# A change to a kernel

A Trainium2 kernel in raw Bass. Each change is traced through the code before it is run; then its result is given, and at the end why.

## The inputs

From the reference program:

~~~python
kernel_name = 'mk_recurrent_d1_jaxref_r8_dc89c3'
~~~

The reference program's inputs, by name, type and shape:

~~~text
L0_attn_x: float32 [8, 512, 128]
L0_attn_Wqkv: float32 [128, 384]
L0_attn_bqkv: float32 [384]
L0_attn_Wg: float32 [128, 341]
L0_attn_bg: float32 [341]
L0_attn_Wu: float32 [128, 341]
L0_attn_bu: float32 [341]
L0_attn_Wd: float32 [341, 128]
L0_attn_bd: float32 [128]
L0_attn_g1: float32 [128]
L0_attn_b1: float32 [128]
L0_attn_g2: float32 [128]
L0_attn_b2: float32 [128]
L0_ffn_cn_w1: float32 [128, 128]
L0_ffn_cn_b1: float32 [128]
L0_ffn_cn_w2: float32 [128, 64]
L0_ffn_cn_b2: float32 [64]
L0_ffn_cn_w3: float32 [64, 32]
L0_ffn_cn_b3: float32 [32]
L0_ffn_cn_w4: float32 [32, 1]
L0_ffn_cn_b4: float32 [1]
L0_ffn_gc_w1: float32 [128, 64]
L0_ffn_gc_b1: float32 [64]
L0_ffn_gc_w2: float32 [64, 32]
L0_ffn_gc_b2: float32 [32]
L0_ffn_gc_w3: float32 [32, 1]
L0_ffn_gc_b3: float32 [1]
L0_ffn_adaptive_range: float32 [1]
~~~

## The kernel

This version passes the check below. Parts that the changes do not touch are left out, as marked.

~~~python
from contextlib import ExitStack
import concourse.bass as bass
from concourse import mybir
F32 = mybir.dt.float32
F32R = mybir.dt.float32r
BF16 = mybir.dt.bfloat16
ALU = mybir.AluOpType
ACT = mybir.ActivationFunctionType
P = 128
BATCHES, SEQ, D = 8, 512, 128
TILES = SEQ // P
NTILE = BATCHES * TILES
HID = 2 * 512 // 3
CHUNKS = -(-HID // P)
CHUNK_ROWS = [min(P, HID - c * P) for c in range(CHUNKS)]
PAIRS = BATCHES // 2
CYCLES = 3
SLOTS = CYCLES * PAIRS
LN_EPS, ATTN_EPS = 1e-5, 1e-6
BASE_COUPLING, W_GLOBAL, W_TOKEN = 0.1, 0.7, 0.3
BLK = D // 4
COLS = ["cn_b1", "cn_b2", "cn_b3", "cn_b4", "range", "gc_b1", "gc_b2", "gc_b3", "g1", "b1"] + \
    [f"bg{c}" for c in range(CHUNKS)] + [f"bu{c}" for c in range(CHUNKS)]
COL = {name: i for i, name in enumerate(COLS)}
SMALL = {"cn_w2": 64, "cn_w3": 64, "cn_w4": 4, "gc_w1": 64, "gc_w2": 32, "gc_w3": P, "eye": P}
SMALL_AT = {n: sum(list(SMALL.values())[:i]) for i, n in enumerate(SMALL)}
def gated_block(nc, x, w_first, w_small, w_ffn, w_down, cols, rows, out):
    x_dram = x.rearrange("b (p t) d -> b p (t d)", t=TILES)
    out_dram = out.rearrange("b (p t) d -> b p (t d)", t=TILES)
    with ExitStack() as ctx:
        def sb(name, shape, dt=F32):
            return ctx.enter_context(nc.sbuf_tensor(name, shape, dt))
        def sem(name):
            return ctx.enter_context(nc.semaphore(name))
# ... lines 35 to 38 left out
        col = sb("col", [P, len(COLS)])
# ... lines 40 to 43 left out
        minus_one = sb("minus_one", [P, 1])
        minus_half = sb("minus_half", [P, TILES])
        half_b4 = sb("half_b4", [P, 1])
        half_gb3 = sb("half_gb3", [P, 1])
        gain = sb("gain", [P, 2])
        bffn = sb("bffn", [P, 2 * CHUNKS])
        eye = small[:, SMALL_AT["eye"]:SMALL_AT["eye"] + P]
        def sm(name, rows_=P):
            return small[0:rows_, SMALL_AT[name]:SMALL_AT[name] + SMALL[name]]
        row_bqkv, row_bd, row_b1 = row[:, 0:384], row[:, 384:512], row[:, 512:640]
        row_g1, row_g2, row_b2 = row[:, 640:768], row[:, 768:896], row[:, 896:1024]
        x_tok = sb("x_tok", [P, BATCHES, TILES, D])
        xn_tok = sb("xn_tok", [P, BATCHES, TILES, D])
# ... lines 57 to 61 left out
        ffn_raw = r_flat[:, 640:640 + 2 * HID]
# ... lines 63 to 68 left out
        q_stage = sb("q_stage", [P, 2, 2, SEQ])
        eq, qf = q_stage[:, 0], q_stage[:, 1]
        h1 = q_stage
        ek, kf = sb("ek", [P, 2, D]), sb("kf", [P, 2, D])
        v1 = sb("v1", [P, 2, D + 1])
        kv_sb = sb("kv_sb", [P, 2, D + 1])
        u1, x1n = sb("u1", [P, 2, TILES, D]), sb("x1n", [P, 2, TILES, D])
        h2, h3 = sb("h2", [P, 2, SEQ]), sb("h3", [P, 2, SEQ // 2])
# ... lines 77 to 91 left out
        rden = sb("rden", [P, BATCHES, TILES])
        sum_hi, sum_lo, ctx_sum = sb("sum_hi", [P, BATCHES]), sb("sum_lo", [P, BATCHES]), sb("ctx_sum", [P, BATCHES])
        gh1, gh2, gt = sb("gh1", [P, BATCHES]), sb("gh2", [P, BATCHES]), sb("gt", [P, BATCHES])
# ... lines 95 to 98 left out
        bank = [ctx.enter_context(nc.psum_tensor(f"bank{i}", [P, SEQ], F32)) for i in range(6)]
        bank67 = ctx.enter_context(nc.psum_tensor("bank67", [P, TILES, SEQ // 2], F32))
        ps_xT, ps_x1T, ps_q, ps_k, ps_kv, ps_num = bank[0], bank[0], bank[2], [bank[3], bank[4], bank[1]], bank[5], bank67
        ps_h1, ps_h2 = [bank[3], bank[4]], [bank[0], bank[2]]
        ps_h3 = [bank[5][:, 0:SEQ // 2], bank67[:, 2, :]]
        ps_gf = bank[5][:, 400:400 + 3 * BATCHES].rearrange("p (a b) -> p a b", a=3)
        ps_bf = bank[5][:, 440:440 + 2 * CHUNKS]
        ps_z = bank67[:, 0, 0:SLOTS * 8].rearrange("p (s n) -> p s n", s=SLOTS)
        ps_gate, ps_up, ps_down = [bank[0], bank[1]], [bank[2], bank[3]], [bank[4], bank[5]]
        x_loaded = [sem(f"x_loaded{b}") for b in range(BATCHES)]
        first_loaded, small_loaded, ffn_loaded = sem("first_loaded"), sem("small_loaded"), sem("ffn_loaded")
        down_loaded, cols_loaded, rows_loaded = sem("down_loaded"), sem("cols_loaded"), sem("rows_loaded")
        first_ready, bias_ready, ffn_ready, bffn_ps, bffn_ready = [
            sem(n) for n in ("first_ready", "bias_ready", "ffn_ready", "bffn_ps", "bffn_ready")]
# ... lines 113 to 117 left out
        xT_ps, xT_hi_ready, xT_lo_ready = sem("xT_ps"), sem("xT_hi_ready"), sem("xT_lo_ready")
        q_ps, eq_ready, qf_ready = sem("q_ps"), sem("eq_ready"), sem("qf_ready")
        k_ps, ek_ready, kf_ready, v_ready, pq_ready = [sem(n) for n in ("k_ps", "ek_ready", "kf_ready", "v_ready", "pq_ready")]
        kv_ps, kv_ready, num_ps, u1_ready = sem("kv_ps"), sem("kv_ready"), sem("num_ps"), sem("u1_ready")
        x1n_ready, x1T_ps, x1_hi_ready, x1_lo_ready, x1g_ready = [
            sem(n) for n in ("x1n_ready", "x1T_ps", "x1_hi_ready", "x1_lo_ready", "x1g_ready")]
        ctx_ready, gf_ps, gf_act, base_ready = sem("ctx_ready"), sem("gf_ps"), sem("gf_act"), sem("base_ready")
# ... lines 125 to 129 left out
        down_ps, u2_ready, un_ready = sem("down_ps"), sem("u2_ready"), sem("un_ready")
# ... lines 131 to 152 left out
        def _(pool):
            steps = [0]
            def link(ins):
                steps[0] += 1
                ins.then_inc(pool_step, 1)
                pool.wait_ge(pool_step, steps[0])
# ... lines 159 to 162 left out
            def norm_x(b):
                link(power(0, b))
                for t in range(TILES):
                    last = pool.tensor_scalar(xn_tok[:, b, t], x_tok[:, b, t], nm[0][:, b, t:t + 1],
                                              rstd[0][:, b, t:t + 1], ALU.add, ALU.mult)
                last.then_inc(xn_ready, 1)
            def rstd_of(i, b):
                link(power(i, b))
                pool.tensor_tensor(nmr[i][:, b], nm[i][:, b], rstd[i][:, b], ALU.mult).then_inc(rstd_ready[i], 1)
            def scale_x1(b):
                pool.wait_ge(x1n_ready, b + 1)
                if b == 0:
                    pool.wait_ge(rows_loaded, 16)
                pool.tensor_tensor(x1g[:, b], x1n[:, b % 2], row_g1.unsqueeze(1).to_broadcast([P, TILES, D]),
                                   ALU.mult).then_inc(x1g_ready, 1)
            def twist_x(b):
                pool.wait_ge(xn_ready, b + 1)
                for to, frm, s in ((0, 2, 1.0), (1, 3, -1.0), (2, 0, -1.0), (3, 1, 1.0)):
                    last = pool.tensor_scalar(tx_tok[:, b, :, to * BLK:(to + 1) * BLK],
                                              xn_tok[:, b, :, frm * BLK:(frm + 1) * BLK], s, 0.0, ALU.mult, ALU.add)
                last.then_inc(tx_ready, 1)
            def s_pair(j):
                pool.wait_ge(r_ready, j + 1)
                n0, n1 = 8 * j, 8 * j + 8
                c0 = cpl[:, j].rearrange("p a t -> p (a t)").unsqueeze(2).to_broadcast([P, 8, D])
                link(pool.tensor_tensor(pq[:, n0:n1, 0], pq[:, n0:n1, 0], c0, ALU.mult))
                pool.tensor_tensor(pq[:, n0:n1, 1], pq[:, n0:n1, 1], pq[:, n0:n1, 0],
                                   ALU.subtract).then_inc(s_ready, 1)
            def ax_pair(j):
                pool.wait_ge(ab_ready, j + 1)
                pool.wait_ge(tx_ready, 2 * j + 2)
                for b in (2 * j, 2 * j + 1):
                    a = ab[:, j, 2, TILES * (b % 2):TILES * (b % 2) + TILES].unsqueeze(2).to_broadcast([P, TILES, D])
                    pool.tensor_tensor(xn_tok[:, b], xn_tok[:, b], a, ALU.mult).then_inc(ax_ready, 1)
            def gate_rows(b):
                pool.wait_ge(g_ready, b + 1)
                pool.tensor_tensor(tx_tok[:, b], xn_tok[:, b], row_g2.unsqueeze(1).to_broadcast([P, TILES, D]),
                                   ALU.mult)
                link(pool.tensor_tensor(xn_tok[:, b], xn_tok[:, b],
                                        row_b2.unsqueeze(1).to_broadcast([P, TILES, D]), ALU.mult))
                pool.tensor_tensor(x_tok[:, b], x_tok[:, b], xn_tok[:, b], ALU.add).then_inc(mn_ready, 1)
            pool.memset(minus_half[:], -0.5).then_inc(pool_const, 1)
            pool.wait_ge(pool_const, 1)
            norm_x(0)
            norm_x(1)
            for b in range(BATCHES + 2):
                if b + 2 < BATCHES:
                    norm_x(b + 2)
                if 1 <= b <= BATCHES:
                    rstd_of(1, b - 1)
                if b < BATCHES:
                    twist_x(b)
                if 2 <= b:
                    scale_x1(b - 2)
            for j in range(PAIRS):
                s_pair(j)
            for j in range(PAIRS):
                ax_pair(j)
            for b in range(BATCHES + 1):
                if b < BATCHES:
# ... lines 223 to 226 left out
        def _(act):
            def hi_x(b):
                act.wait_ge(xT_ps, b + 1)
                if b >= 2:
                    act.wait_ge(k_ps, TILES * (b - 1))
                act.activation(xT_hi[:, b % 2], ps_xT[:], ACT.Identity,
                               accum_out=sum_hi[:, b:b + 1]).then_inc(xT_hi_ready, 1)
            def exp_q(b):
                act.wait_ge(q_ps, b + 1)
                if b >= 2:
                    act.wait_ge(qf_ready, b - 1)
                act.activation(eq[:, b % 2], ps_q[:], ACT.Exp, bias=minus_one[:, 0:1]).then_inc(eq_ready, 1)
            def token_tile(n):
                act.wait_ge(k_ps, n + 1)
                if n >= 2:
                    act.wait_ge(kf_ready, n - 1)
                act.activation(ek[:, n % 2], ps_k[n % 3][:, 0:D], ACT.Exp, bias=minus_one[:, 0:1]).then_inc(ek_ready, 1)
                if n >= 2:
                    act.wait_ge(kv_ps, n - 1)
                act.copy(v1[:, n % 2, 0:D], ps_k[n % 3][:, D:2 * D]).then_inc(v_ready, 1)
                act.copy(pq[:, n].rearrange("p a d -> p (a d)"), ps_k[n % 3][:, 2 * D:4 * D]).then_inc(pq_ready, 1)
            def norm_1(b):
                act.wait_ge(rstd_ready[1], b + 1)
                if b >= 2:
                    act.wait_ge(x1T_ps, b - 1)
                    act.wait_ge(x1g_ready, b - 1)
                for t in range(TILES):
                    last = act.activation(x1n[:, b % 2, t], u1[:, b % 2, t], ACT.Identity,
                                          scale=rstd[1][:, b, t:t + 1], bias=nmr[1][:, b, t:t + 1])
                last.then_inc(x1n_ready, 1)
            def hi_x1(b):
                act.wait_ge(x1T_ps, b + 1)
                act.copy(x1_hi[:, b], ps_x1T[:]).then_inc(x1_hi_ready, 1)
            def gelu_1(s):
                for par in range(2):
                    m = 2 * s + par
                    act.wait_ge(h1_ps, m + 1)
                    if s >= 2:
                        act.wait_ge(h2_ps, s - 1)
                    act.activation(h1[:, s % 2, par], ps_h1[par][:], ACT.Gelu,
                                   bias=col[:, COL["cn_b1"]:COL["cn_b1"] + 1]).then_inc(h1_ready, 1)
            def gelu_2(s):
                act.wait_ge(h2_ps, s + 1)
                if s >= 2:
                    act.wait_ge(h3_ps, s - 1)
                act.activation(h2[:, s % 2], ps_h2[s % 2][:], ACT.Gelu,
                               bias=col[:, COL["cn_b2"]:COL["cn_b2"] + 1]).then_inc(h2_ready, 1)
            def gelu_3(s):
                act.wait_ge(h3_ps, s + 1)
                if s >= 2:
                    act.wait_ge(z_ps, s - 1)
                act.activation(h3[:, s % 2], ps_h3[s % 2], ACT.Gelu,
                               bias=col[:, COL["cn_b3"]:COL["cn_b3"] + 1]).then_inc(h3_ready, 1)
            def tanh_z(s):
                act.wait_ge(z_ps, s + 1)
                act.activation(tt[:, s].rearrange("p par (ch u) -> p u ch par", ch=2),
                               ps_z[:, s].rearrange("p (u ch par) -> p u ch par", u=2, ch=2), ACT.Tanh,
                               bias=half_b4[:, 0:1], scale=0.5).then_inc(tt_ready, 1)
            def silu_o(b):
                act.wait_ge(o_ready, b + 1)
                act.activation(xn_tok[:, b], xn_tok[:, b], ACT.Silu).then_inc(g_ready, 1)
            def silu_gate(n):
                b, c = divmod(n, CHUNKS)
                act.wait_ge(gate_ps, n + 1)
                if n >= 2:
                    act.wait_ge(hid_ready, n - 1)
                if n == 0:
                    act.wait_ge(bffn_ready, 1)
                m = CHUNK_ROWS[c]
                act.activation(sg[n % 2][0:m], ps_gate[n % 2][0:m], ACT.Silu,
                               bias=bffn[0:m, c:c + 1]).then_inc(sg_ready, 1)
            def norm_2(b):
                act.wait_ge(rstd_ready[2], b + 1)
                if b >= 2:
                    act.wait_ge(y_ready, b - 1)
                for t in range(TILES):
                    last = act.activation(un[b % 2][:, t], u2[b % 2][:, t], ACT.Identity,
                                          scale=rstd[2][:, b, t:t + 1], bias=nmr[2][:, b, t:t + 1])
                last.then_inc(un_ready, 1)
            act.wait_ge(consts_ready, 1)
            hi_x(0)
            for b in range(BATCHES + 1):
                if b + 1 < BATCHES:
                    hi_x(b + 1)
                if b < BATCHES:
                    exp_q(b)
                    for t in range(TILES):
                        token_tile(TILES * b + t)
                if 2 <= b:
                    hi_x1(b - 2)
                if b >= 1:
                    norm_1(b - 1)
            act.wait_ge(cols_ready, 1)
            act.wait_ge(gf_ps, 1)
            act.activation(gh1[0:64], ps_gf[0:64, 0], ACT.Gelu, scale=1.0 / SEQ,
                           bias=col[0:64, COL["gc_b1"]:COL["gc_b1"] + 1]).then_inc(gf_act, 1)
            act.wait_ge(gf_ps, 2)
            act.activation(gh2[0:32], ps_gf[0:32, 1], ACT.Gelu,
                           bias=col[0:32, COL["gc_b2"]:COL["gc_b2"] + 1]).then_inc(gf_act, 1)
            act.wait_ge(gf_ps, 3)
            act.activation(gt[:], ps_gf[:, 2], ACT.Tanh, scale=0.5, bias=half_gb3[:, 0:1]).then_inc(gf_act, 1)
            for s in range(SLOTS + 2):
                if s < SLOTS:
                    gelu_1(s)
                if s == 0:
                    hi_x1(BATCHES - 1)
                if 1 <= s <= SLOTS:
                    gelu_3(s - 1)
                if s >= 2:
                    tanh_z(s - 2)
                if s < SLOTS:
                    gelu_2(s)
            for b in range(BATCHES + 2):
                if b < BATCHES:
                    for c in range(CHUNKS):
                        silu_gate(CHUNKS * b + c)
                    silu_o(b)
                if 2 <= b:
                    norm_2(b - 2)
        @block.vector
        def _(dve):
            steps = [0]
# ... lines 349 to 352 left out
            def link(ins):
                mark(ins)
                dve.wait_ge(dve_step, steps[0])
            def stats(i, b, src):
                for t in range(TILES):
                    last = dve.bn_stats(st[i][:, b, t], src[:, t])
# ... lines 359 to 361 left out
                link(last)
                dve.tensor_scalar(nm[i][:, b], mv[i][:, b, :, 0], -1.0, None, ALU.mult).then_inc(mean_ready[i], 1)
            def stats_x(b):
                dve.wait_ge(x_loaded[b], 16)
                stats(0, b, x_tok[:, b])
            def lo_x(b):
                dve.wait_ge(xT_hi_ready, b + 1)
                if b >= 2:
                    dve.wait_ge(k_ps, TILES * (b - 1))
                dve.scalar_tensor_tensor(out=xT_lo[:, b % 2], in0=ps_xT[:], scalar=1.0,
                                         in1=xT_hi[:, b % 2].bitcast(F32), op0=ALU.mult, op1=ALU.subtract,
                                         accum_out=sum_lo[:, b:b + 1]).then_inc(xT_lo_ready, 1)
            def feature_q(b):
                dve.wait_ge(eq_ready, b + 1)
                if b >= 2:
                    dve.wait_ge(num_ps, b - 1)
                dve.scalar_tensor_tensor(out=qf[:, b % 2], in0=eq[:, b % 2], scalar=1.0, in1=ps_q[:],
                                         op0=ALU.min, op1=ALU.max).then_inc(qf_ready, 1)
            def feature_k(n):
                dve.wait_ge(pq_ready, n + 1)
                if n >= 2:
                    dve.wait_ge(kv_ps, n - 1)
                dve.scalar_tensor_tensor(out=kf[:, n % 2], in0=ek[:, n % 2], scalar=1.0, in1=ps_k[n % 3][:, 0:D],
                                         op0=ALU.min, op1=ALU.max).then_inc(kf_ready, 1)
            def copy_kv(b):
                dve.wait_ge(kv_ps, TILES * (b + 1))
                if b >= 2:
                    dve.wait_ge(num_ps, b - 1)
                dve.tensor_copy(kv_sb[:, b % 2], ps_kv[:, 0:D + 1]).then_inc(kv_ready, 1)
            def attend(b):
                dve.wait_ge(num_ps, b + 1)
                link(dve.tensor_scalar(den[:, b], ps_num[:, :, D], ATTN_EPS, None, ALU.add))
                link(dve.reciprocal(rden[:, b], den[:, b]))
                if b >= 2:
                    dve.wait_ge(x1n_ready, b - 1)
                for t in range(TILES):
                    last = dve.scalar_tensor_tensor(out=u1[:, b % 2, t], in0=ps_num[:, t, 0:D],
                                                    scalar=rden[:, b, t:t + 1], in1=xn_tok[:, b, t],
                                                    op0=ALU.mult, op1=ALU.add)
                last.then_inc(u1_ready, 1)
                dve.wait_ge(u1_ready, b + 1)
                stats(1, b, u1[:, b % 2])
            def lo_x1(b):
                dve.wait_ge(x1_hi_ready, b + 1)
                dve.tensor_tensor(x1_lo[:, b], ps_x1T[:], x1_hi[:, b].bitcast(F32), ALU.subtract).then_inc(x1_lo_ready, 1)
            def coupling(s):
                j = s % PAIRS
# ... lines 409 to 435 left out
            def o3(b):
                j = b // 2
                dve.wait_ge(ax_ready, b + 1)
                for t in range(TILES):
                    i = TILES * (b % 2) + t
                    last = dve.scalar_tensor_tensor(out=xn_tok[:, b, t], in0=tx_tok[:, b, t],
                                                    scalar=ab[:, j, 3, i:i + 1], in1=xn_tok[:, b, t],
                                                    op0=ALU.mult, op1=ALU.add)
                last.then_inc(o_ready, 1)
            def hidden(n):
                b, c = divmod(n, CHUNKS)
                m = CHUNK_ROWS[c]
                dve.wait_ge(up_ps, n + 1)
                dve.wait_ge(sg_ready, n + 1)
                if b >= 2:
                    dve.wait_ge(down_ps, b - 1)
                dve.scalar_tensor_tensor(out=hid[b % 2][0:m, c], in0=ps_up[n % 2][0:m],
                                         scalar=bffn[0:m, CHUNKS + c:CHUNKS + c + 1], in1=sg[n % 2][0:m],
                                         op0=ALU.add, op1=ALU.mult).then_inc(hid_ready, 1)
# ... lines 455 to 463 left out
            def finish(b):
                dve.wait_ge(un_ready, b + 1)
                dve.wait_ge(mn_ready, b + 1)
                if b >= 2:
                    dve.wait_ge(y_stored[b % 2], 16 * (b // 2))
                link(dve.tensor_tensor(yb[b % 2], un[b % 2], tx_tok[:, b], ALU.mult))
                dve.tensor_tensor(yb[b % 2], yb[b % 2], x_tok[:, b], ALU.add).then_inc(y_ready, 1)
# ... lines 471 to 498 left out
            lo_x(0)
            dve.wait_ge(cols_loaded, 16)
            dve.tensor_scalar(half_b4[:], col[:, COL["cn_b4"]:COL["cn_b4"] + 1], 0.5, None, ALU.mult)
            dve.tensor_scalar(half_gb3[:], col[:, COL["gc_b3"]:COL["gc_b3"] + 1], 0.5, None, ALU.mult)
            dve.tensor_scalar(gain[:, 0:1], col[:, COL["range"]:COL["range"] + 1], W_GLOBAL, None, ALU.mult)
            dve.tensor_scalar(gain[:, 1:2], col[:, COL["range"]:COL["range"] + 1], W_TOKEN, None,
                              ALU.mult).then_inc(cols_ready, 1)
            for b in range(BATCHES + 2):
                if b + 2 < BATCHES:
                    stats_x(b + 2)
                if b + 1 < BATCHES:
                    lo_x(b + 1)
                if b < BATCHES:
                    feature_q(b)
                    for t in range(TILES):
                        feature_k(TILES * b + t)
                    copy_kv(b)
                if 1 <= b <= BATCHES:
                    attend(b - 1)
                if b == 1:
                    dve.wait_ge(ffn_loaded, 16)
                    link(dve.tensor_scalar(ffn_scaled[:], ffn_raw[:], col[:, COL["g1"]:COL["g1"] + 1], None, ALU.mult))
                    link(dve.tensor_copy(ffn_hi[:], ffn_scaled[:]))
                    dve.tensor_tensor(ffn_lo[:], ffn_scaled[:], ffn_hi[:].bitcast(F32),
                                      ALU.subtract).then_inc(ffn_ready, 1)
                if b == BATCHES:
                    dve.wait_ge(xT_hi_ready, BATCHES)
                    dve.wait_ge(xT_lo_ready, BATCHES)
                    dve.tensor_tensor(ctx_sum[:], sum_hi[:], sum_lo[:], ALU.add).then_inc(ctx_ready, 1)
                if 2 <= b:
                    lo_x1(b - 2)
                if b == BATCHES:
                    dve.wait_ge(bffn_ps, 1)
                    for c, m in enumerate(CHUNK_ROWS):
                        last = dve.tensor_tensor(bffn[0:m, c::CHUNKS], ps_bf[0:m, c::CHUNKS],
                                                 col[0:m, COL["bg0"] + c::CHUNKS], ALU.add)
                    last.then_inc(bffn_ready, 1)
            dve.wait_ge(gf_act, 3)
            dve.tensor_scalar(base[:], gt[:], gain[:, 0:1], BASE_COUPLING, ALU.mult, ALU.add).then_inc(base_ready, 1)
            for s in range(SLOTS):
                coupling(s)
                if s < 2 * PAIRS:
                    next_r(s)
                else:
                    scalars_ab(s - 2 * PAIRS)
            for b in range(2):
                o3(b)
            for b in range(BATCHES + 2):
                if b < BATCHES:
                    for c in range(CHUNKS):
                        hidden(CHUNKS * b + c)
                if 1 <= b <= BATCHES:
                    residual_2(b - 1)
                if b + 2 < BATCHES:
                    o3(b + 2)
                if b >= 2:
                    finish(b - 2)
        @block.tensor
        def _(pe):
            def transposes(dst, src):
                for t in range(TILES):
                    last = pe.transpose(dst[:, t * P:(t + 1) * P], src[:, t], eye)
                return last
            def transpose_x(b):
                pe.wait_ge(xn_ready, b + 1)
                if b >= 1:
                    pe.wait_ge(xT_lo_ready, b)
                if b >= 4:
                    pe.wait_ge(x1_lo_ready, b - 3)
                transposes(ps_xT, xn_tok[:, b]).then_inc(xT_ps, 1)
            def project_q(b):
                pe.wait_ge(xT_lo_ready, b + 1)
                if b == 0:
                    pe.wait_ge(first_ready, 1)
                    pe.wait_ge(bias_ready, 1)
                if b >= 1:
                    pe.wait_ge(qf_ready, b)
                hi, lo = xT_hi[:, b % 2], xT_lo[:, b % 2]
                wq = slice(4 * D, 5 * D)
                pe.matmul(ps_q[:], first_hi[:, wq], hi, start=True, stop=False)
                pe.matmul(ps_q[:], first_hi[:, wq], lo, start=False, stop=False)
                pe.matmul(ps_q[:], first_lo[:, wq], hi, start=False, stop=False)
                pe.matmul(ps_q[:], bias3[:, 0:D], ones_bf[:], start=False, stop=True).then_inc(q_ps, 1)
            def project_tokens(n):
                b, t = divmod(n, TILES)
                if n >= 3:
                    pe.wait_ge(kf_ready, n - 2)
                dst = ps_k[n % 3]
                hi, lo = xT_hi[:, b % 2, t * P:(t + 1) * P], xT_lo[:, b % 2, t * P:(t + 1) * P]
                pe.matmul(dst[:], hi, first_hi[:, 0:4 * D], start=True, stop=False)
                pe.matmul(dst[:], hi, first_lo[:, 0:4 * D], start=False, stop=False)
                pe.matmul(dst[:, 0:2 * D], ones_bf[:, 0:P], bias3[:, D:3 * D], start=False, stop=False)
                pe.matmul(dst[:], lo, first_hi[:, 0:4 * D], start=False, stop=True).then_inc(k_ps, 1)
            def sum_kv(n):
                b, t = divmod(n, TILES)
                pe.wait_ge(kf_ready, n + 1)
                pe.wait_ge(v_ready, n + 1)
                if t == 0 and b >= 1:
                    pe.wait_ge(kv_ready, b)
                pe.matmul(ps_kv[:, 0:D + 1], kf[:, n % 2], v1[:, n % 2], start=(t == 0),
                          stop=(t == TILES - 1)).then_inc(kv_ps, 1)
            def numerator(b):
                pe.wait_ge(kv_ready, b + 1)
                pe.wait_ge(qf_ready, b + 1)
                if b >= 1:
                    pe.wait_ge(u1_ready, b)
                for t in range(TILES):
                    last = pe.matmul(ps_num[:, t, 0:D + 1], qf[:, b % 2, t * P:(t + 1) * P], kv_sb[:, b % 2],
                                     start=True, stop=True)
                last.then_inc(num_ps, 1)
            def transpose_x1(b):
                pe.wait_ge(x1n_ready, b + 1)
                if b >= 1:
                    pe.wait_ge(x1_lo_ready, b)
                pe.wait_ge(xT_lo_ready, min(b + 4, BATCHES))
                transposes(ps_x1T, x1n[:, b % 2]).then_inc(x1T_ps, 1)
            def layer_1(s):
                cycle, j = divmod(s, PAIRS)
                if cycle >= 1:
                    pe.wait_ge(r_ready, s - PAIRS + 1)
                for par in range(2):
                    m = 2 * s + par
                    if m >= 2:
                        pe.wait_ge(h1_ready, m - 1)
                    n0 = 2 * TILES * j + TILES * par
                    src = pq[:, n0:n0 + TILES, 0] if cycle == 0 else r_tok[:, n0:n0 + TILES]
                    transposes(ps_h1[par], src).then_inc(h1_ps, 1)
            def layer_2(s):
                pe.wait_ge(h1_ready, 2 * s + 2)
# ... lines 628 to 646 left out
                    last = pe.matmul(ps_z[:, s, 4 * u:4 * u + 4], h3[:, s % 2, u * P:(u + 1) * P], sm("cn_w4"),
                                     start=True, stop=True)
                last.then_inc(z_ps, 1)
            def gate_up(n):
                b, c = divmod(n, CHUNKS)
                m = CHUNK_ROWS[c]
                if n >= 2:
                    pe.wait_ge(sg_ready, n - 1)
                for k, (dst, done) in enumerate(((ps_gate, gate_ps), (ps_up, up_ps))):
                    if k == 1 and n >= 2:
                        pe.wait_ge(hid_ready, n - 1)
                    w = slice(k * HID + c * P, k * HID + c * P + m)
                    pe.matmul(dst[n % 2][0:m], ffn_hi[:, w], x1_hi[:, b], start=True, stop=False)
                    pe.matmul(dst[n % 2][0:m], ffn_hi[:, w], x1_lo[:, b], start=False, stop=False)
                    pe.matmul(dst[n % 2][0:m], ffn_lo[:, w], x1_hi[:, b], start=False, stop=True).then_inc(done, 1)
            def down(b):
                pe.wait_ge(hid_ready, CHUNKS * (b + 1))
                if b >= 2:
                    pe.wait_ge(u2_ready, b - 1)
                dst = ps_down[b % 2]
                for t in range(TILES):
                    pe.matmul(dst[:, t * P:(t + 1) * P], ones_bf[:, 0:P], bias3[:, 3 * D:4 * D], start=True, stop=False)
                    for c, m in enumerate(CHUNK_ROWS):
                        last = pe.matmul(dst[:, t * P:(t + 1) * P], hid[b % 2][0:m, c, t * P:(t + 1) * P],
                                         wd[0:m, c], start=False, stop=(c == CHUNKS - 1))
                last.then_inc(down_ps, 1)
            pe.wait_ge(small_loaded, 16)
            transpose_x(0)
            for b in range(BATCHES):
                if b + 1 < BATCHES:
                    transpose_x(b + 1)
                project_q(b)
                for t in range(TILES):
                    project_tokens(TILES * b + t)
                    if t >= 1:
                        sum_kv(TILES * b + t - 1)
                    if t == 1 and b >= 1:
                        numerator(b - 1)
                    if t == 3 and b >= 2:
                        transpose_x1(b - 2)
                sum_kv(TILES * b + TILES - 1)
            pe.wait_ge(kv_ready, BATCHES)
            pe.wait_ge(ffn_loaded, 16)
            pe.wait_ge(cols_loaded, 16)
            for i in range(2 * CHUNKS):
                k, c = divmod(i, CHUNKS)
                m = CHUNK_ROWS[c]
                last = pe.matmul(ps_bf[0:m, i:i + 1], ffn_raw[:, k * HID + c * P:k * HID + c * P + m],
                                 col[:, COL["b1"]:COL["b1"] + 1], start=True, stop=True)
            last.then_inc(bffn_ps, 1)
            numerator(BATCHES - 1)
            transpose_x1(BATCHES - 2)
            pe.wait_ge(ctx_ready, 1)
            pe.wait_ge(bffn_ready, 1)
            pe.matmul(ps_gf[0:64, 0], sm("gc_w1"), ctx_sum[:], start=True, stop=True).then_inc(gf_ps, 1)
            pe.wait_ge(gf_act, 1)
            pe.matmul(ps_gf[0:32, 1], sm("gc_w2", 64), gh1[0:64], start=True, stop=True).then_inc(gf_ps, 1)
            pe.wait_ge(gf_act, 2)
            pe.matmul(ps_gf[:, 2], sm("gc_w3", 32), gh2[0:32], start=True, stop=True).then_inc(gf_ps, 1)
            pe.wait_ge(kf_ready, NTILE)
            pe.wait_ge(pq_ready, NTILE)
            for s in range(SLOTS + 2):
                if s < SLOTS:
                    layer_1(s)
                if s == 0:
                    pe.wait_ge(u1_ready, BATCHES)
                    pe.wait_ge(gf_act, 3)
                if s == 0:
                    transpose_x1(BATCHES - 1)
                    pe.wait_ge(x1_lo_ready, BATCHES)
                if 1 <= s <= SLOTS:
                    layer_3(s - 1)
                if s >= 2:
                    layer_4(s - 2)
                if s < SLOTS:
                    layer_2(s)
            pe.wait_ge(h1_ready, 2 * SLOTS)
            pe.wait_ge(h2_ready, SLOTS)
            pe.wait_ge(h3_ready, SLOTS)
            pe.wait_ge(ffn_ready, 1)
            pe.wait_ge(x1_lo_ready, BATCHES)
            pe.wait_ge(down_loaded, 16)
            pe.wait_ge(bffn_ready, 1)
            for b in range(BATCHES + 1):
                if b < BATCHES:
                    for c in range(CHUNKS):
                        gate_up(CHUNKS * b + c)
                if b >= 1:
                    down(b - 1)
def kernel(**inputs):
    import numpy as np
    import concourse.bacc as bacc
# ... lines 739 to 760 left out
    cols = [w["cn_b1"], np.tile(w["cn_b2"], 2), np.tile(w["cn_b3"], 4), np.repeat(w["cn_b4"], P),
# ... lines 762 to 770 left out
    for name, v in sent.items():
        v = np.ascontiguousarray(v)
        arrays[f"in_{name}"] = v
        args.append(nc.dram_tensor(f"in_{name}", v.shape, mybir.dt.from_np(v.dtype), kind="ExternalInput").ap())
    out = nc.dram_tensor("out", sent["x"].shape, F32, kind="ExternalOutput").ap()
# ... lines 776 to 779 left out
~~~

## The check

Each version is built for the chip and then run in the instruction-level simulator with its race detector on. The run must end, and the outputs must be finite and agree with the reference within bounds. A version can fail by a data race, a semaphore race, a deadlock, NaN or inf, wrong values, a read of memory that it has not written, or a refusal by the build. The simulator fills memory that was never written with NaN and refuses most reads of bytes that still belong to an earlier tile.

## Change 1, to the kernel above

~~~diff
--- before.py
+++ after.py
@@ -69,8 +69,8 @@
         q_stage = sb("q_stage", [P, 2, 2, SEQ])
         eq, qf = q_stage[:, 0], q_stage[:, 1]
         h1 = q_stage
-        ek, kf = sb("ek", [P, 2, D]), sb("kf", [P, 2, D])
-        v1 = sb("v1", [P, 2, D + 1])
+        ek, kf = sb("ek", [P, 3, D]), sb("kf", [P, 3, D])
+        v1 = sb("v1", [P, 3, D + 1])
         kv_sb = sb("kv_sb", [P, 2, D + 1])
         u1, x1n = sb("u1", [P, 2, TILES, D]), sb("x1n", [P, 2, TILES, D])
         h2, h3 = sb("h2", [P, 2, SEQ]), sb("h3", [P, 2, SEQ // 2])
@@ -99,7 +99,7 @@
         bank = [ctx.enter_context(nc.psum_tensor(f"bank{i}", [P, SEQ], F32)) for i in range(6)]
         bank67 = ctx.enter_context(nc.psum_tensor("bank67", [P, TILES, SEQ // 2], F32))
         ps_xT, ps_x1T, ps_q, ps_k, ps_kv, ps_num = bank[0], bank[0], bank[2], [bank[3], bank[4], bank[1]], bank[5], bank67
-        ps_h1, ps_h2 = [bank[3], bank[4]], [bank[0], bank[2]]
+        ps_h1, ps_h2 = [bank[3], bank[4]], [bank[2], bank[1]]
         ps_h3 = [bank[5][:, 0:SEQ // 2], bank67[:, 2, :]]
         ps_gf = bank[5][:, 400:400 + 3 * BATCHES].rearrange("p (a b) -> p a b", a=3)
         ps_bf = bank[5][:, 440:440 + 2 * CHUNKS]
@@ -208,14 +208,16 @@
             for b in range(BATCHES + 2):
                 if b + 2 < BATCHES:
                     norm_x(b + 2)
-                if 1 <= b <= BATCHES:
-                    rstd_of(1, b - 1)
                 if b < BATCHES:
                     twist_x(b)
-                if 2 <= b:
-                    scale_x1(b - 2)
+                if b >= 2:
+                    rstd_of(1, b - 2)
+                if b >= 3:
+                    scale_x1(b - 3)
             for j in range(PAIRS):
                 s_pair(j)
+                if j == 0:
+                    scale_x1(BATCHES - 1)
             for j in range(PAIRS):
                 ax_pair(j)
             for b in range(BATCHES + 1):
@@ -238,12 +240,12 @@
                 act.activation(eq[:, b % 2], ps_q[:], ACT.Exp, bias=minus_one[:, 0:1]).then_inc(eq_ready, 1)
             def token_tile(n):
                 act.wait_ge(k_ps, n + 1)
-                if n >= 2:
-                    act.wait_ge(kf_ready, n - 1)
-                act.activation(ek[:, n % 2], ps_k[n % 3][:, 0:D], ACT.Exp, bias=minus_one[:, 0:1]).then_inc(ek_ready, 1)
-                if n >= 2:
-                    act.wait_ge(kv_ps, n - 1)
-                act.copy(v1[:, n % 2, 0:D], ps_k[n % 3][:, D:2 * D]).then_inc(v_ready, 1)
+                if n >= 3:
+                    act.wait_ge(kf_ready, n - 2)
+                act.activation(ek[:, n % 3], ps_k[n % 3][:, 0:D], ACT.Exp, bias=minus_one[:, 0:1]).then_inc(ek_ready, 1)
+                if n >= 3:
+                    act.wait_ge(kv_ps, n - 2)
+                act.copy(v1[:, n % 3, 0:D], ps_k[n % 3][:, D:2 * D]).then_inc(v_ready, 1)
                 act.copy(pq[:, n].rearrange("p a d -> p (a d)"), ps_k[n % 3][:, 2 * D:4 * D]).then_inc(pq_ready, 1)
             def norm_1(b):
                 act.wait_ge(rstd_ready[1], b + 1)
@@ -305,17 +307,16 @@
                 last.then_inc(un_ready, 1)
             act.wait_ge(consts_ready, 1)
             hi_x(0)
-            for b in range(BATCHES + 1):
-                if b + 1 < BATCHES:
-                    hi_x(b + 1)
-                if b < BATCHES:
-                    exp_q(b)
-                    for t in range(TILES):
-                        token_tile(TILES * b + t)
-                if 2 <= b:
-                    hi_x1(b - 2)
-                if b >= 1:
-                    norm_1(b - 1)
+            for b in range(BATCHES):
+                exp_q(b)
+                for t in range(TILES):
+                    token_tile(TILES * b + t)
+                    if t == 0 and b >= 4:
+                        hi_x1(b - 4)
+                    if t == 1 and b >= 3:
+                        norm_1(b - 3)
+                    if t == 2 and b + 1 < BATCHES:
+                        hi_x(b + 1)
             act.wait_ge(cols_ready, 1)
             act.wait_ge(gf_ps, 1)
             act.activation(gh1[0:64], ps_gf[0:64, 0], ACT.Gelu, scale=1.0 / SEQ,
@@ -328,8 +329,10 @@
             for s in range(SLOTS + 2):
                 if s < SLOTS:
                     gelu_1(s)
-                if s == 0:
-                    hi_x1(BATCHES - 1)
+                if s < 4:
+                    hi_x1(BATCHES - 4 + s)
+                if s < 3:
+                    norm_1(BATCHES - 3 + s)
                 if 1 <= s <= SLOTS:
                     gelu_3(s - 1)
                 if s >= 2:
@@ -338,11 +341,13 @@
                     gelu_2(s)
             for b in range(BATCHES + 2):
                 if b < BATCHES:
-                    for c in range(CHUNKS):
-                        silu_gate(CHUNKS * b + c)
+                    silu_gate(CHUNKS * b)
+                if b >= 2:
+                    norm_2(b - 2)
+                if b < BATCHES:
+                    silu_gate(CHUNKS * b + 1)
+                    silu_gate(CHUNKS * b + 2)
                     silu_o(b)
-                if 2 <= b:
-                    norm_2(b - 2)
         @block.vector
         def _(dve):
             steps = [0]
@@ -379,26 +384,31 @@
                                          op0=ALU.min, op1=ALU.max).then_inc(qf_ready, 1)
             def feature_k(n):
                 dve.wait_ge(pq_ready, n + 1)
-                if n >= 2:
-                    dve.wait_ge(kv_ps, n - 1)
-                dve.scalar_tensor_tensor(out=kf[:, n % 2], in0=ek[:, n % 2], scalar=1.0, in1=ps_k[n % 3][:, 0:D],
+                if n >= 3:
+                    dve.wait_ge(kv_ps, n - 2)
+                dve.scalar_tensor_tensor(out=kf[:, n % 3], in0=ek[:, n % 3], scalar=1.0, in1=ps_k[n % 3][:, 0:D],
                                          op0=ALU.min, op1=ALU.max).then_inc(kf_ready, 1)
             def copy_kv(b):
                 dve.wait_ge(kv_ps, TILES * (b + 1))
                 if b >= 2:
                     dve.wait_ge(num_ps, b - 1)
                 dve.tensor_copy(kv_sb[:, b % 2], ps_kv[:, 0:D + 1]).then_inc(kv_ready, 1)
-            def attend(b):
+            def attend(b, tiles):
+                if tiles[0] == 0:
+                    invert_den(b)
+                for t in tiles:
+                    last = dve.scalar_tensor_tensor(out=u1[:, b % 2, t], in0=ps_num[:, t, 0:D],
+                                                    scalar=rden[:, b, t:t + 1], in1=xn_tok[:, b, t],
+                                                    op0=ALU.mult, op1=ALU.add)
+                if tiles[-1] == TILES - 1:
+                    last.then_inc(u1_ready, 1)
+            def invert_den(b):
                 dve.wait_ge(num_ps, b + 1)
                 link(dve.tensor_scalar(den[:, b], ps_num[:, :, D], ATTN_EPS, None, ALU.add))
                 link(dve.reciprocal(rden[:, b], den[:, b]))
                 if b >= 2:
                     dve.wait_ge(x1n_ready, b - 1)
-                for t in range(TILES):
-                    last = dve.scalar_tensor_tensor(out=u1[:, b % 2, t], in0=ps_num[:, t, 0:D],
-                                                    scalar=rden[:, b, t:t + 1], in1=xn_tok[:, b, t],
-                                                    op0=ALU.mult, op1=ALU.add)
-                last.then_inc(u1_ready, 1)
+            def stats_u1(b):
                 dve.wait_ge(u1_ready, b + 1)
                 stats(1, b, u1[:, b % 2])
             def lo_x1(b):
@@ -503,40 +513,51 @@
             dve.tensor_scalar(gain[:, 0:1], col[:, COL["range"]:COL["range"] + 1], W_GLOBAL, None, ALU.mult)
             dve.tensor_scalar(gain[:, 1:2], col[:, COL["range"]:COL["range"] + 1], W_TOKEN, None,
                               ALU.mult).then_inc(cols_ready, 1)
-            for b in range(BATCHES + 2):
-                if b + 2 < BATCHES:
-                    stats_x(b + 2)
+            stats_x(2)
+            for b in range(BATCHES):
+                feature_q(b)
+                feature_k(TILES * b)
+                if b >= 2:
+                    attend(b - 2, (0, 1))
+                feature_k(TILES * b + 1)
+                if b >= 1:
+                    copy_kv(b - 1)
+                if b >= 2:
+                    attend(b - 2, (2, 3))
+                if b >= 4:
+                    lo_x1(b - 4)
+                feature_k(TILES * b + 2)
+                if b >= 2:
+                    stats_u1(b - 2)
                 if b + 1 < BATCHES:
                     lo_x(b + 1)
-                if b < BATCHES:
-                    feature_q(b)
-                    for t in range(TILES):
-                        feature_k(TILES * b + t)
-                    copy_kv(b)
-                if 1 <= b <= BATCHES:
-                    attend(b - 1)
+                feature_k(TILES * b + 3)
+                if b + 3 < BATCHES:
+                    stats_x(b + 3)
                 if b == 1:
                     dve.wait_ge(ffn_loaded, 16)
                     link(dve.tensor_scalar(ffn_scaled[:], ffn_raw[:], col[:, COL["g1"]:COL["g1"] + 1], None, ALU.mult))
                     link(dve.tensor_copy(ffn_hi[:], ffn_scaled[:]))
                     dve.tensor_tensor(ffn_lo[:], ffn_scaled[:], ffn_hi[:].bitcast(F32),
                                       ALU.subtract).then_inc(ffn_ready, 1)
-                if b == BATCHES:
-                    dve.wait_ge(xT_hi_ready, BATCHES)
-                    dve.wait_ge(xT_lo_ready, BATCHES)
-                    dve.tensor_tensor(ctx_sum[:], sum_hi[:], sum_lo[:], ALU.add).then_inc(ctx_ready, 1)
-                if 2 <= b:
-                    lo_x1(b - 2)
-                if b == BATCHES:
-                    dve.wait_ge(bffn_ps, 1)
-                    for c, m in enumerate(CHUNK_ROWS):
-                        last = dve.tensor_tensor(bffn[0:m, c::CHUNKS], ps_bf[0:m, c::CHUNKS],
-                                                 col[0:m, COL["bg0"] + c::CHUNKS], ALU.add)
-                    last.then_inc(bffn_ready, 1)
+            dve.wait_ge(xT_lo_ready, BATCHES)
+            dve.tensor_tensor(ctx_sum[:], sum_hi[:], sum_lo[:], ALU.add).then_inc(ctx_ready, 1)
+            copy_kv(BATCHES - 1)
+            dve.wait_ge(bffn_ps, 1)
+            for c, m in enumerate(CHUNK_ROWS):
+                last = dve.tensor_tensor(bffn[0:m, c::CHUNKS], ps_bf[0:m, c::CHUNKS],
+                                         col[0:m, COL["bg0"] + c::CHUNKS], ALU.add)
+            last.then_inc(bffn_ready, 1)
+            for b in (BATCHES - 2, BATCHES - 1):
+                attend(b, range(TILES))
+                stats_u1(b)
+                lo_x1(b - 2)
             dve.wait_ge(gf_act, 3)
             dve.tensor_scalar(base[:], gt[:], gain[:, 0:1], BASE_COUPLING, ALU.mult, ALU.add).then_inc(base_ready, 1)
             for s in range(SLOTS):
                 coupling(s)
+                if s < 2:
+                    lo_x1(BATCHES - 2 + s)
                 if s < 2 * PAIRS:
                     next_r(s)
                 else:
@@ -545,12 +566,15 @@
                 o3(b)
             for b in range(BATCHES + 2):
                 if b < BATCHES:
-                    for c in range(CHUNKS):
-                        hidden(CHUNKS * b + c)
+                    hidden(CHUNKS * b)
+                if b + 2 < BATCHES:
+                    o3(b + 2)
+                if b < BATCHES:
+                    hidden(CHUNKS * b + 1)
                 if 1 <= b <= BATCHES:
                     residual_2(b - 1)
-                if b + 2 < BATCHES:
-                    o3(b + 2)
+                if b < BATCHES:
+                    hidden(CHUNKS * b + 2)
                 if b >= 2:
                     finish(b - 2)
         @block.tensor
@@ -563,8 +587,8 @@
                 pe.wait_ge(xn_ready, b + 1)
                 if b >= 1:
                     pe.wait_ge(xT_lo_ready, b)
-                if b >= 4:
-                    pe.wait_ge(x1_lo_ready, b - 3)
+                if b >= 5:
+                    pe.wait_ge(x1_lo_ready, b - 4)
                 transposes(ps_xT, xn_tok[:, b]).then_inc(xT_ps, 1)
             def project_q(b):
                 pe.wait_ge(xT_lo_ready, b + 1)
@@ -595,7 +619,7 @@
                 pe.wait_ge(v_ready, n + 1)
                 if t == 0 and b >= 1:
                     pe.wait_ge(kv_ready, b)
-                pe.matmul(ps_kv[:, 0:D + 1], kf[:, n % 2], v1[:, n % 2], start=(t == 0),
+                pe.matmul(ps_kv[:, 0:D + 1], kf[:, n % 3], v1[:, n % 3], start=(t == 0),
                           stop=(t == TILES - 1)).then_inc(kv_ps, 1)
             def numerator(b):
                 pe.wait_ge(kv_ready, b + 1)
@@ -610,7 +634,7 @@
                 pe.wait_ge(x1n_ready, b + 1)
                 if b >= 1:
                     pe.wait_ge(x1_lo_ready, b)
-                pe.wait_ge(xT_lo_ready, min(b + 4, BATCHES))
+                pe.wait_ge(xT_lo_ready, min(b + 5, BATCHES))
                 transposes(ps_x1T, x1n[:, b % 2]).then_inc(x1T_ps, 1)
             def layer_1(s):
                 cycle, j = divmod(s, PAIRS)
@@ -659,32 +683,35 @@
                     pe.matmul(dst[n % 2][0:m], ffn_hi[:, w], x1_hi[:, b], start=True, stop=False)
                     pe.matmul(dst[n % 2][0:m], ffn_hi[:, w], x1_lo[:, b], start=False, stop=False)
                     pe.matmul(dst[n % 2][0:m], ffn_lo[:, w], x1_hi[:, b], start=False, stop=True).then_inc(done, 1)
-            def down(b):
+            def down(b, tiles):
                 pe.wait_ge(hid_ready, CHUNKS * (b + 1))
                 if b >= 2:
                     pe.wait_ge(u2_ready, b - 1)
                 dst = ps_down[b % 2]
-                for t in range(TILES):
+                for t in tiles:
                     pe.matmul(dst[:, t * P:(t + 1) * P], ones_bf[:, 0:P], bias3[:, 3 * D:4 * D], start=True, stop=False)
                     for c, m in enumerate(CHUNK_ROWS):
                         last = pe.matmul(dst[:, t * P:(t + 1) * P], hid[b % 2][0:m, c, t * P:(t + 1) * P],
                                          wd[0:m, c], start=False, stop=(c == CHUNKS - 1))
-                last.then_inc(down_ps, 1)
+                if tiles[-1] == TILES - 1:
+                    last.then_inc(down_ps, 1)
             pe.wait_ge(small_loaded, 16)
             transpose_x(0)
             for b in range(BATCHES):
-                if b + 1 < BATCHES:
-                    transpose_x(b + 1)
                 project_q(b)
                 for t in range(TILES):
-                    project_tokens(TILES * b + t)
-                    if t >= 1:
-                        sum_kv(TILES * b + t - 1)
-                    if t == 1 and b >= 1:
+                    n = TILES * b + t
+                    project_tokens(n)
+                    if t == 0 and b >= 4:
+                        transpose_x1(b - 4)
+                    if n >= 2:
+                        sum_kv(n - 2)
+                    if t == 2 and b + 1 < BATCHES:
+                        transpose_x(b + 1)
+                    if t == 3 and b >= 1:
                         numerator(b - 1)
-                    if t == 3 and b >= 2:
-                        transpose_x1(b - 2)
-                sum_kv(TILES * b + TILES - 1)
+            sum_kv(NTILE - 2)
+            sum_kv(NTILE - 1)
             pe.wait_ge(kv_ready, BATCHES)
             pe.wait_ge(ffn_loaded, 16)
             pe.wait_ge(cols_loaded, 16)
@@ -695,7 +722,6 @@
                                  col[:, COL["b1"]:COL["b1"] + 1], start=True, stop=True)
             last.then_inc(bffn_ps, 1)
             numerator(BATCHES - 1)
-            transpose_x1(BATCHES - 2)
             pe.wait_ge(ctx_ready, 1)
             pe.wait_ge(bffn_ready, 1)
             pe.matmul(ps_gf[0:64, 0], sm("gc_w1"), ctx_sum[:], start=True, stop=True).then_inc(gf_ps, 1)
@@ -711,9 +737,8 @@
                 if s == 0:
                     pe.wait_ge(u1_ready, BATCHES)
                     pe.wait_ge(gf_act, 3)
-                if s == 0:
-                    transpose_x1(BATCHES - 1)
-                    pe.wait_ge(x1_lo_ready, BATCHES)
+                if s < 4:
+                    transpose_x1(BATCHES - 4 + s)
                 if 1 <= s <= SLOTS:
                     layer_3(s - 1)
                 if s >= 2:
@@ -728,11 +753,11 @@
             pe.wait_ge(down_loaded, 16)
             pe.wait_ge(bffn_ready, 1)
             for b in range(BATCHES + 1):
-                if b < BATCHES:
-                    for c in range(CHUNKS):
+                for c in range(CHUNKS):
+                    if b < BATCHES:
                         gate_up(CHUNKS * b + c)
-                if b >= 1:
-                    down(b - 1)
+                    if b >= 1 and c < 2:
+                        down(b - 1, (2 * c, 2 * c + 1))
 def kernel(**inputs):
     import numpy as np
     import concourse.bacc as bacc
~~~

### Trace

1. Hunks in order.
   - `ek`, `kf`, `v1` go from two slots to three.
   - `ps_h2` moves from banks 0, 2 to banks 2, 1.
   - Pool: `rstd_of(1, b - 2)` and `scale_x1(b - 3)` run one trip later, and `scale_x1(7)` moves after `s_pair(0)`.
   - ACT `token_tile`: modulus 3, with waits on `kf_ready` and `kv_ps` of `n - 2`.
   - ACT main loop: `hi_x1(b - 4)`, `norm_1(b - 3)` and `hi_x(b + 1)` are woven between tiles.
   - ACT gelu loop: takes `hi_x1(4..7)` and `norm_1(5..7)`. `norm_2` is placed after the first `silu_gate`.
   - DVE: `feature_k` modulus 3; `attend` split into `attend`, `invert_den`, `stats_u1`; main loop rewoven; a tail for batches 6 and 7; `lo_x1(6)` and `lo_x1(7)` inside the coupling loop; final loop rewoven.
   - PE: `transpose_x` and `transpose_x1` thresholds; `sum_kv` modulus 3 and two tiles late; `down` split; `transpose_x1(4..7)` in the layer loop; `transpose_x1(6)` and the wait `x1_lo_ready, BATCHES` at s = 0 removed.

2. Three-slot tiles. Tile 3 reuses slot 0: ACT waits `kf_ready` 1 for `ek` and `kv_ps` 1 for `v1`, and DVE waits `kv_ps` 1 for `kf`. At n = 31 the counts are 29, 29, 29, which cover tile 28 in the same slot. PE reads `kf[:, n % 3]` and `v1[:, n % 3]` after `kf_ready, n + 1` and `v_ready, n + 1`. The ones column of `v1` is set in left-out lines, so whether slot 2 receives it cannot be settled. Growth is about 1.5 KiB per partition, with no total available.

3. Does the late `sum_kv` stall against `copy_kv`? For b = 3, PE issues `sum_kv(11)` at n = 13, so `kv_ps` reaches 12. DVE runs `copy_kv(2)` after `feature_k(13)`, waiting for 12, then raises `kv_ready` to 3. PE's `sum_kv(12)` at n = 14 waits `kv_ready` 3. `project_tokens(14)` waits only `kf_ready` 12. No circle, and the bank 5 read is ordered before the next `start=True`.

4. Bank 0 is shared by `ps_xT` and `ps_x1T`. Middle trip b = 5:
   - PE after `project_tokens(20)` does `transpose_x1(1)`, waiting `x1n_ready` 2 (`norm_1(1)`, ACT trip 4, t = 1), `x1_lo_ready` 1 and `xT_lo_ready` 6.
   - ACT does `hi_x1(1)` after `token_tile(20)`; DVE does `lo_x1(1)` before `feature_k(22)`.
   - PE at t = 2 does `transpose_x(6)`, waiting `x1_lo_ready` 2.
   Each reader of bank 0 is closed before the next write.

5. `u1` and its statistics in the loop. At trip b, `attend(b - 2, ...)` needs `num_ps` b - 1, from `numerator(b - 2)` at trip b - 1, t = 3. For b = 7, `attend(5)` also waits `x1n_ready` 4, from `norm_1(3)` at ACT trip 6. `norm_1(4)` at trip 7 needs `rstd_ready[1]` 5, following `stats_u1(4)` of DVE trip 6. Pool reaches `rstd_of(1, 4)` at its trip 6 after `scale_x1(2)`, whose `x1n_ready` 3 comes from ACT trip 5. All of these point backwards.

6. State at the end of the main loops. PE has done `transpose_x1` 0 to 3, so `x1T_ps` = 4. ACT has done `hi_x1` 0 to 3 and `norm_1` 0 to 4, so `x1_hi_ready` = 4 and `x1n_ready` = 5. DVE has done `lo_x1` 0 to 3 and `attend` 0 to 5, so `u1_ready` = 6.

7. First part of the tail. DVE raises `ctx_ready`, then `copy_kv(7)` gives `kv_ready` 8. PE runs the bias matmuls and raises `bffn_ps`; DVE adds the biases and raises `bffn_ready`. `attend(6)` needs `num_ps` 7 (from trip 7) and `x1n_ready` 5 (present), so `u1_ready` becomes 7. PE's `numerator(7)` waits `u1_ready` 7 and proceeds. The three `ps_gf` matmuls and ACT's three activations finish, with `gf_act` at 3; none of these needs later DVE work.

8. Does DVE reach `attend(7)`? The tail is
   `for b in (BATCHES - 2, BATCHES - 1): attend(b, range(TILES)); stats_u1(b); lo_x1(b - 2)`.
   After `stats_u1(6)` comes `lo_x1(4)`, which begins `dve.wait_ge(x1_hi_ready, b + 1)`, a wait for 5. The count is 4. Only `hi_x1(4)` on ACT gives the fifth.

9. ACT at s = 0 runs `gelu_1(0)`, fed by PE's `layer_1(0)`, then `hi_x1(BATCHES - 4 + s)` = `hi_x1(4)`. That waits `x1T_ps` 5, while the count is 4. The fifth increment is `transpose_x1(4)`.

10. PE at s = 0 runs `layer_1(0)`, then the kept lines
    `pe.wait_ge(u1_ready, BATCHES)` and `pe.wait_ge(gf_act, 3)`,
    and only then `transpose_x1(BATCHES - 4 + s)` = `transpose_x1(4)`. The first wait needs `u1_ready` 8, while the count is 7. The eighth increment is in `attend(7)`, which follows `lo_x1(4)` on the DVE.

11. Could some other increment release it? `u1_ready` rises only in `attend`, `x1T_ps` only in `transpose_x1`, and `x1_hi_ready` only in `hi_x1`; the unprinted functions have names and semaphores of other stages. Each engine's stream stops at its own wait, so reordering inside a queue is no escape: the Trainium skill's PSUM page calls the ScalarE and VectorE queues strict FIFO, and PE pulls only weight loads ahead. The circle is PE (`u1_ready` 8) to DVE (`x1_hi_ready` 5) to ACT (`x1T_ps` 5) to PE.

12. A second circle lies in the same place: `attend(7)` waits `x1n_ready` 6, from `norm_1(5)`, which ACT issues after `hi_x1(4)`. The old order avoided both, since `norm_1` and all `x1T` except batch 7 were finished before the PE wait.

13. Remaining places. `ps_h2` in banks 2 and 1 is first written by `layer_2(0)`, which PE issues after the stuck wait. The rewoven gate and down loops, `norm_2` and the `down` halves also come later and cannot be met. `gelu_1(0)` writes `q_stage[:, 0]`, which is `eq`; its last DVE reader `feature_q(7)` precedes `ctx_ready` and hence `gf_ps`.

14. Weighing. The unseen ones column is undecided and is not counted. No printed line gives a race in the main loop. The circle of steps 8 to 10 is certain on every schedule, with `u1_ready` at 7, `x1_hi_ready` at 4 and `x1T_ps` at 4. The forecast is a hang at the start of the layer loop.

Verdict before the run: it deadlocks (chance of passing: 3 in 100).

### Result

The version deadlocked.

~~~text
DeadlockException: Deadlock detected!
simulate(): machine quiescent with 21 timeline(s) still parked — deadlock:
  core 0 I-1456: parked on SemWait { wait: SyncWait { sync_type: semaphore, id: 149, ant_name: Some("x1_hi_ready"), wait_mode: sem_ge_imm, wait_value: Some(5), wait_reg: None }, receive_overhead_ns: 7 }
  core 0 I-2407: parked on SemWait { wait: SyncWait { sync_type: semaphore, id: 146, ant_name: Some("u1_ready"), wait_mode: sem_ge_imm, wait_value: Some(8), wait_reg: None }, receive_overhead_ns: 12 }
  core 0 I-254: parked on SemWait { wait: SyncWait { sync_type: semaphore, id: 147, ant_name: Some("x1n_ready"), wait_mode: sem_ge_imm, wait_value: Some(6), wait_reg: None }, receive_overhead_ns: 35 }
[cut]
~~~

## Trying a fix

Steps 8 to 10 found it: `x1_hi_ready` 5 is DVE's `lo_x1(4)`, `u1_ready` 8 is PE's wait. `x1n_ready` 6 is Pool's `scale_x1(5)`, a bystander; ACT's wait is in the cut part. PE must transpose batch 4 before waiting; that opens step 12's circle too.

~~~diff
--- before.py
+++ after.py
@@ -735,9 +735,9 @@
                 if s < SLOTS:
                     layer_1(s)
+                if s < 4:
+                    transpose_x1(BATCHES - 4 + s)
                 if s == 0:
                     pe.wait_ge(u1_ready, BATCHES)
                     pe.wait_ge(gf_act, 3)
-                if s < 4:
-                    transpose_x1(BATCHES - 4 + s)
                 if 1 <= s <= SLOTS:
                     layer_3(s - 1)
~~~

`transpose_x1(4)` needs only counts already present. `hi_x1(4)`, `norm_1(5)` and `lo_x1(4)` then free `attend(7)`, which precedes `lo_x1(5)`, so PE's wait ends. Batches 5 to 7 follow one slot apart. Bank 0 is guarded by `x1_lo_ready`; banks 5 to 7 keep their waits before `layer_3`. No space is added. The left-out ones column of `v1` and the unexercised final loops could still hide a fault. Chance of passing: 86 in 100.

The patched version passed the check.

The run confirms that moving the two waits behind `transpose_x1(4)` opens both circles of the trace; the patched version was not run on a chip. It cures the fault and takes back no line of the change. It keeps the `u1_ready` wait at s = 0, so `layer_2(0)` and `layer_3(0)` still stand behind `attend(7)`. By the index in `gelu_3`, `bank67` is first rewritten at s = 2, where that wait could also go.

## Why change 1 failed

A wait for at least a count must have its increment reachable without work queued behind the wait itself; this comes from the code's semaphore counts. In the passing kernel the same PE wait was harmless: `attend(7)` preceded `lo_x1(6)`, and `norm_1(5)` lay in ACT's main loop. A chip would hang too: the Trainium skill's page on debugging hangs lists unsatisfiable waits as a cause.

The trace in hindsight. The forecast was right. Steps 8 to 10 decided it, and they hold against the message.

The second circle of step 12 is gone from the patched version as well. `attend(7)` still waits for `x1n_ready` 6, but `transpose_x1(4)` no longer stands behind `u1_ready` 8.

Step 2 left open the ones column of `v1` slot 2, on left-out lines. The patched version keeps the three slots and those lines, and its outputs passed, so the slot likely receives its ones. Step 11 also leans on unprinted functions, for who increments the semaphores; the parked waits agree with it, and so does the pass.

To carry over. When stages are moved from a main loop to its tail, write each engine's tail as a list with semaphore counts and follow every wait, kept or moved, to its increment. A wait that was harmless before the move, such as `u1_ready` at s = 0, can stand in front of work that its own producer now needs.
